# A change to a kernel

A Trainium2 kernel in raw Bass. Each change is traced through the code before it is run; then its result is given, and at the end why.

## The inputs

From the reference program:

~~~python
kernel_name = 'mk_seq_preln_d1_jaxref_r8_3cba2c'
~~~

The reference program's inputs, by name, type and shape:

~~~text
L0_attn_x: float32 [8, 1024, 128]
L0_attn_W_in: float32 [512, 128]
L0_attn_conv_w: float32 [256, 1, 4]
L0_attn_conv_b: float32 [256]
L0_attn_W_x: float32 [32, 256]
L0_attn_W_dt: float32 [16, 256]
L0_attn_b_dt: float32 [16]
L0_attn_A_log: float32 [16]
L0_attn_D: float32 [256]
L0_attn_W_out: float32 [128, 256]
L0_ffn_sW1: float32 [1, 128, 512]
L0_ffn_sb1: float32 [1, 512]
L0_ffn_sW2: float32 [1, 512, 128]
L0_ffn_sb2: float32 [1, 128]
L0_ffn_rW1: float32 [15, 128, 256]
L0_ffn_rb1: float32 [15, 256]
L0_ffn_rW2: float32 [15, 256, 128]
L0_ffn_rb2: float32 [15, 128]
L0_ffn_gW: float32 [128, 15]
L0_ffn_gb: float32 [15]
~~~

## The kernel

This version passes the check below. Parts that the changes do not touch are left out, as marked.

~~~python
from contextlib import ExitStack
import concourse.bass as bass
from concourse import mybir
FP32 = mybir.dt.float32
BF16 = mybir.dt.bfloat16
U32 = mybir.dt.uint32
I32 = mybir.dt.int32
ALU = mybir.AluOpType
ACT = mybir.ActivationFunctionType
AX = mybir.AxisListType
P = 128
NB = 8
L = 1024
C = L // P
# ... lines 15 to 22 left out
K_PARTS = [0, 0, 1, 1, 0, 2]
Q_PARTS = [0, 1, 0, 1, 2, 0]
NCMB = len(K_PARTS)
KR = NCMB * N
NX = 15
NE = 16
TOPK = 3
F = 256
FH = F // P
FS = 512
# ... lines 33 to 39 stand in the diff
QB = 512
NQ = TOK // QB
class Tile:
    def __init__(self, i, c, un):
        self.i, self.c, self.un = i, c, un
    def at(self, per, k):
        return self.i * (self.un * per) + (self.c * per + k)
    def uses(self, bufs, per):
        return self.i * (self.un // bufs * per) + (self.c // bufs + 1) * per
    def next(self, d=1):
# ... lines 50 to 57 stand in the diff
        return self.i + self.c // 2, self.c % 2
def j_at(j):
    at = j.index()
    return slice(at, at + 1) if isinstance(at, int) else bass.ds(at, 1)
def every(eng, prologue, step, count, un):
    prologue()
    for c in range(un):
        step(Tile(0, c, un), 0)
    with eng.Fori(0, (count - 2 * un) // un) as i:
        for c in range(un, 2 * un):
            step(Tile(i, c, un), 0)
    for c in range(count - un, count):
        step(Tile(0, c, un), count - c)
class Batch:
    def __init__(self, i, c):
        self.i, self.c = i, c
    def at(self, per, k):
        return self.i * (2 * per) + (self.c * per + k)
    def uses(self, per):
        return self.i * per + (self.c // 2 + 1) * per
    @property
    def par(self):
        return self.c % 2
    def next(self, d=1):
        return Batch(self.i, self.c + d)
    def index(self):
        return self.i * 2 + self.c
def wait(eng, sem, value):
    if isinstance(value, int) and value <= 0:
        return
    eng.wait_ge(sem, value)
def wait_all(eng, *waits):
    ready = [(s, v if isinstance(v, int) else eng.snap(v)) for s, v in waits]
    for s, v in ready:
        wait(eng, s, v)
def build(nc, d, out):
    ctx, first, second = ExitStack(), ExitStack(), ExitStack()
    with ctx:
        stack = [ctx]
        def sb(name, shape, dt=FP32):
            return stack[0].enter_context(nc.sbuf_tensor(name, shape, dt))
        def pb(name, shape, dt=FP32):
            return ctx.enter_context(nc.psum_tensor(name, shape, dt))
        def sem(name):
            return ctx.enter_context(nc.semaphore(name))
        ident = sb("ident", [P, P]); GK = sb("GK", [P, NB, TOPK, C])
        TROW = sb("TROW", [1, NT], I32); TEXP = sb("TEXP", [1, NT], I32); TTAIL = sb("TTAIL", [1, NE], I32)
        gt = sb("gt", [1, 16]); zt = sb("zt", [P, XW_]); gtp = sb("gtp", [1, 10]); mh1 = sb("mh1", [1, 1])
# ... lines 106 to 112 left out
        gw = sb("gw", [P, NE]); gb = sb("gb", [P, NE]); sb2 = sb("sb2", [P, P]); iota = sb("iota", [P, NE])
        idc = sb("idc", [P, TOPK, C]); ereg = sb("ereg", [P, NE]); tri = sb("tri", [P, P]); tilei = sb("tilei", [1, NT])
# ... lines 115 to 117 left out
        XT = sb("XT", [P, L]); CA = sb("CA", [P, EH, L])
        U = [sb(f"U{k}", [P, EH, L]) for k in range(2)]
        ZS = [sb(f"ZS{k}", [P, EH, L]) for k in range(2)]
        UT = [sb(f"UT{k}", [P, C, E]) for k in range(2)]
        D0 = sb("D0", [P, C, N]); AB = sb("AB", [P, C, N]); LN1 = sb("LN1", [P, C, N]); DEL = sb("DEL", [P, C, N])
        GG = sb("GG", [P, C, N]); DB = sb("DB", [P, C, N]); CT = sb("CT", [P, C, N]); TM = sb("TM", [P, C, N]); M0 = sb("M0", [P, C])
        KE = sb("KE", [P, 2, C, N]); W = sb("W", [P, C * C * N]); EX = sb("EX", [P, LV + 1, P])
        X = sb("X", [P, LV, P]); R = sb("R", [P, LV, P]); PT = sb("PT", [P, 3, LV * P], BF16); PTQ = sb("PTQ", [P, 3, LV * HALF], BF16)
        QF = sb("QF", [P, P]); QM = [sb(f"QM{k}", [P, C, P]) for k in range(2)]
        XK = sb("XK", [KR, C, LV * P], BF16); XQ = sb("XQ", [KR, C, LV * HALF], BF16)
# ... lines 128 to 146 stand in the diff
        second.close()
        stack[0] = ctx
        WD = [pb(f"WD{k}", [P, 1024]) for k in range(2)]
        SM = pb("SM", [P, 512]); PA = pb("PA", [P, CG, P]); PM = [pb(f"PM{k}", [P, 2, CG, HALF]) for k in range(2)]
        dk = nc.dram_tensor("dk", [3, C, N, LV * P], BF16)
        dq = nc.dram_tensor("dq", [3, C, N, LV * HALF], BF16)
        dx2t = nc.dram_tensor("dx2t", [P, NB, L], FP32)
        dacc = nc.dram_tensor("dacc", [NB, C, P, P], FP32)
        dslot = nc.dram_tensor("dslot", [NX * REG + SPARE * P, XW_], FP32)
        dy = nc.dram_tensor("dy", [TOPK * TOK, P], FP32)
        d_st, d_sc, d_z, d_tail = sem("d_stored"), sem("d_dispatched"), sem("d_spare"), sem("d_tails")
        p_x2t, p_lg, p_rk = sem("pe_x2t"), sem("pe_logits"), sem("pe_ranks")
        a_xc, a_x2t, a_ex, a_end = sem("act_xcopies"), sem("act_x2t"), sem("act_gates"), sem("act_end")
        v_ve2, v_xw, v_ids, v_lg, v_mk, v_pos, v_tab, v_zt = [sem("dve_" + x) for x in "var2 xw ids logits masks slots tables zt".split()]
# ... lines 161 to 167 stand in the diff
        d_q = [sem(f"d_block{k}") for k in range(2)]; d_o2 = [sem(f"d_out{k}") for k in range(2)]
        p_s1, p_s2, a_s, v_q = sem("pe_shared_hidden"), sem("pe_shared"), sem("act_shared"), sem("dve_combined")
        g_c2 = sem("pool_acc_first")
        g_rs2, g_acc = sem("pool_rstd2"), sem("pool_acc")
        d_c, d_w, d_r, d_o = sem("d_const"), sem("d_parts_written"), sem("d_parts_read"), sem("d_out")
        d_x = [sem(f"d_x{k}") for k in range(2)]; d_xr = [sem(f"d_xr{k}") for k in range(2)]
        (p_xnt, p_xi, p_z, p_bcd, p_ut, p_dec, p_lv, p_hb, p_a, p_m, p_y, p_out) = [
            sem("pe_" + s) for s in "xnt xi z bcd ut dec lv hb a m y out".split()]
        (a_k, a_xt, a_c0, a_z, a_u, a_hb, a_ut, a_sp, a_ln, a_ke, a_e, a_h, a_m) = [
            sem("act_" + s) for s in "const xt c0 z u hb ut sp ln ke e hi mid".split()]
        (v_k, v_ln, v_ve, v_conv, v_ab, v_g, v_m0, v_w, v_x, v_r, v_l, v_m, v_gate, v_x1, v_c) = [
            sem("dve_" + s) for s in "const ln var conv ab g m0 w x rest lo merge gate x1 chain".split()]
        g_rs, g_dg, g_qm, g_gate, g_c = [sem("pool_" + s) for s in "rstd diag qm gate chain".split()]
# ... lines 181 to 184 left out
        def steps(eng, prologue, step):
# ... lines 186 to 188 left out
            with eng.Fori(0, (NB - 4) // 2) as i:
                step(Batch(i, 2))
                step(Batch(i, 3))
            for b in (NB - 2, NB - 1, NB):
                step(Batch(0, b))
        def has(b):
            if not isinstance(b.i, int):
                return True, True, True
            return b.c < NB - 1, b.c < NB, b.c > 0
        SLOT = {"xnt": 0, "xi0": 1, "xi1": 0, "z0": 1, "z1": 0, "x2t": 1, "ua": 0, "ub": 1, "y0": 0, "lg": 1, "lv": 0, "rk": 1,
                "y1": 0, "out": 1}
        consts = [(ident, "ident"), (onesm, "onesm"), (tlv, "tlv"), (tend, "tend"), (msk, "msk"), (rowmask, "rowmask"),
# ... lines 201 to 205 left out
        def _(sp):
# ... lines 207 to 210 left out
            def parts(n):
                fresh, merged, landed = n.at(1, 1), n.at(4, 0), n.at(32, 32)
                if not isinstance(n.i, int):
# ... lines 214 to 222 left out
            def number(b):
                return b.index() if isinstance(b.i, int) else sp.snap(b.index())
            def load(b):
                at = number(b.next(2))
                sp.wait_ge(v_ln, b.at(1, 1))
                sp.dma_start(XL[b.par][:], xv[at]).then_inc(d_x[b.par], 16)
            def residual(b):
                at = number(b)
                wait(sp, v_x1, b.at(1, -1))
                sp.dma_start(XR[b.par][:], xv[at]).then_inc(d_xr[b.par], 16)
            def store(m):
                at = number(m)
                sp.wait_ge(a_x2t, m.at(1, 1))
                sp.dma_start(dx2t[:, at, :], X2T[:]).then_inc(d_st, 16)
            def store_acc(b):
                at = number(b)
                sp.wait_ge(g_acc, b.at(1, 1))
                sp.dma_start(dacc[at].rearrange("c p e -> p c e"), ACC[:]).then_inc(d_ac, 16)
            def step(b):
                front, back, route = has(b)
                if front and route and not (isinstance(b.i, int) and b.c > NB - 3):
                    load(b)
                if back:
                    residual(b)
                if route:
                    store(b.next(-1))
                if front:
                    parts(b.next())
                if back:
                    store_acc(b)
            def prologue(b):
                sp.wait_ge(v_zt, 1)
                for k in range(SPARE):
                    sp.dma_start(dslot[NX * REG + k * P:NX * REG + (k + 1) * P], zt[:]).then_inc(d_z, 16)
# ... lines 257 to 260 left out
            for e in range(NX):
                at = sp.value_load(TTAIL[0:1, e:e + 1], min_val=0, max_val=NX * REG - P)
                sp.dma_start(dslot[bass.ds(at, P)], zt[:]).then_inc(d_tail, 16)
            sp.wait_ge(v_first, 1)
            sp.wait_ge(p_first, 1)
            sp.wait_ge(a_first, 1)
            sp.wait_ge(d_sc, 16 * TOPK * C * NB)
            sp.wait_ge(d_ac, 16 * NB)
            sp.wait_ge(d_st, 16 * NB)
            for tile, name in ((W1B, "w1b"), (W2, "w2"), (B2, "b2"), (SW1, "sw1"), (SB1, "sb1"), (SW2, "sw2")):
                sp.dma_start(tile[:], d[name]).then_inc(d_e, 16)
            sp.wait_ge(d_tail, 16 * NX)
# ... lines 273 to 280 stand in the diff
                wait_all(sp, (p_s1, q.at(4, -4)), (v_q, q.at(1, -1)))
                k = q.c % 2
                ts = slice(c * 4, c * 4 + 4)
                sp.dma_start(XQB[k][:], dx2t[:, b, c * QB:(c + 1) * QB]).then_inc(d_q[k], 16)
                sp.dma_start(AQ[k][:], dacc[b, ts].rearrange("c p e -> p c e")).then_inc(d_q[k], 16)
                for r in range(TOPK):
                    src = dy.ap().rearrange("(k b c p) e -> k b p c e", k=TOPK, b=NB, p=P)[r, b, :, ts]
                    sp.dma_start(YQ[k][:, r], src).then_inc(d_q[k], 16)
            def block_out(q):
# ... lines 290 to 297 stand in the diff
                block_out(q)
            block_in(Tile(0, 0, 2))
            for c in range(NQ):
                block(Tile(0, c, 2), NQ - c)
            for k in range(2):
                sp.wait_ge(d_o2[k], 16 * (NQ // 2))
        @block.gpsimd
        def _(g):
            g.memset(mhalf[:], -0.5).then_inc(g_c, 1)
            g.memset(mh1[:], 0.0).then_inc(g_c, 1)
            g.wait_ge(g_c, 2)
            def rstd(n):
                g.wait_ge(v_ve, n.at(1, 1))
                g.tensor_tensor(RS[:], VE[:], mhalf[:], ALU.pow).then_inc(g_rs, 1)
            def diag(n):
                g.wait_ge(v_m0, n.at(1, 1))
                wait(g, v_m, n.at(2, 0))
                for k in range(G):
                    g.tensor_tensor(DG[k][:], ident[:].unsqueeze(1).broadcast_to([P, CG, P]),
                                    M0[:, k * CG:(k + 1) * CG].unsqueeze(2).broadcast_to([P, CG, P]), ALU.mult).then_inc(g_dg, 1)
            def qmask(n):
                g.wait_ge(v_x, n.at(1, 1))
                wait(g, p_y, n.at(2, -2))
                g.tensor_tensor(QM[n.par][:], QF[:].unsqueeze(1).broadcast_to([P, C, P]),
                                rowmask[:].unsqueeze(2).broadcast_to([P, C, P]), ALU.mult).then_inc(g_qm, 1)
            def gate(b, k):
                g.wait_ge(v_gate, b.at(2, k + 1))
                sl = slice(k * 512, k * 512 + 512)
                GT = U[b.par]
                g.tensor_tensor(GT[:, :, sl], GT[:, :, sl], ZS[b.par][:, :, sl], ALU.mult).then_inc(g_gate, 1)
            def rstd2(b):
# ... lines 329 to 340 stand in the diff
                g.tensor_tensor(gtp[:, m.par:m.par + 1], mh1[:], mh1[:], ALU.add)
                for k in range(TOPK):
                    for t in range(C):
                        g.indirect_dma_start(dslot.ap(), bass.IndirectOffsetOnAxis(ap=PU[:, k, t:t + 1], axis=0), XW[:, k, t, :], None).then_inc(d_sc, 16)
            def prologue(b):
                rstd(b)
# ... lines 347 to 378 stand in the diff
            a.activation(aneg[:], alog[:], ACT.Exp).then_inc(a_k, 1)
            def wide(sl):
                return WD[sl]
            def front(n, s0):
                a.wait_ge(p_xnt, n.at(1, 1))
                wait(a, p_z, n.at(2, 0))
                a.activation(XT[:], WD[s0][:], ACT.Copy).then_inc(a_xt, 1)
                for h in range(EH):
                    a.wait_ge(p_xi, n.at(2, h + 1))
                    wait(a, a_u, n.at(2, 0))
                    a.activation(CA[:, h], WD[(s0 + 1 + h) % 2][:], ACT.Identity, scale=conv_w[:, h, 3:4], bias=conv_b[:, h:h + 1]).then_inc(a_c0, 1)
# ... lines 390 to 393 left out
            def silus(n, s0):
                for h in range(EH):
                    a.wait_ge(p_z, n.at(2, h + 1))
                    wait(a, g_gate, n.at(2, -2))
                    a.activation(ZS[n.par][:, h], WD[(s0 + 3 + h) % 2][:], ACT.Silu).then_inc(a_z, 1)
                for h in range(EH):
                    a.wait_ge(v_conv, n.at(2, h + 1))
                    wait(a, p_out, n.at(1, -1))
                    a.activation(U[n.par][:, h], CA[:, h], ACT.Silu).then_inc(a_u, 1)
            def ut(n, s5):
                for h in range(2):
                    a.wait_ge(p_ut, n.at(2, h + 1))
                    wait(a, p_y, n.at(2, -2))
                    a.activation(UT[n.par][:, 4 * h:4 * h + 4, :], WD[(s5 + h) % 2][:].rearrange("p (t e) -> p t e", e=E), ACT.Copy).then_inc(a_ut, 1)
# ... lines 408 to 413 left out
            def expo(n, s8):
                a.wait_ge(p_dec, n.at(1, 1))
                wait(a, v_w, n.at(1, 0))
                a.activation(KE[:], SM[:, 0:2 * C * N].rearrange("p (a c n) -> p a c n", a=2, n=N), ACT.Exp).then_inc(a_ke, 1)
                a.wait_ge(p_lv, n.at(1, 1))
                wait(a, v_x, n.at(1, 0))
                a.activation(EX[:], WD[s8][:].rearrange("p (l t) -> p l t", t=P), ACT.Exp).then_inc(a_e, 1)
            def split(n):
                a.wait_ge(v_x, n.at(1, 1))
                wait(a, d_w, n.at(32, 0))
                a.activation(PT[:, 0], X[:].rearrange("p l t -> p (l t)"), ACT.Copy).then_inc(a_h, 1)
# ... lines 425 to 431 stand in the diff
            def x2t(m):
                a.wait_ge(p_x2t, m.at(1, 1))
                wait(a, p_lg, m.at(1, 0))
                wait(a, d_st, m.at(16, 0))
                a.activation(X2T[:], WD[SLOT["x2t"]][:], ACT.Copy).then_inc(a_x2t, 1)
            def gates(m):
                a.wait_ge(v_lg, m.at(1, 1))
                a.activation(DT[:], DT[:], ACT.Exp).then_inc(a_ex, 1)
            def prologue(b):
                front(b, 0); silus(b, 0); ut(b, SLOT["ua"]); soft(b); expo(b, SLOT["lv"]); split(b)
            def step(b):
                front_, back, route = has(b)
                n, m = b.next(), b.next(-1)
                if front_:
                    front(n, 0)
                if back:
# ... lines 448 to 450 left out
                if route:
# ... lines 452 to 454 left out
                if route:
# ... lines 456 to 458 left out
                if back:
                    copies(b)
            steps(a, prologue, step)
            a.wait_ge(a_xc, 2 * NB)
            a.wait_ge(a_ex, NB)
            a.sem_inc(a_first, 1)
            def hidden(j, left):
                a.wait_ge(p_1, j.at(1, 1))
                wait(a, p_2, j.at(1, -1))
                for h in range(FH):
                    x = a.activation(HT[j.c % 2][:, h], WD[1][:, (j.c % 2) * 512 + h * P:(j.c % 2) * 512 + (h + 1) * P], ACT.Gelu,
                                     bias=WS[j.c % 2][:, F + h:F + h + 1])
                x.then_inc(a_g, 1)
            every(a, lambda: None, hidden, NT, UN)
            def shared(q, left):
                for f in range(FS // P):
# ... lines 475 to 477 left out
                    a.activation(HS[q.c % 2][:, f], WD[f // 2][:, (f % 2) * QB:(f % 2 + 1) * QB], ACT.Gelu, bias=SB1[:, f:f + 1]).then_inc(a_s, 1)
            every(a, lambda: None, shared, NQ, 2)
        @block.vector
        def _(v):
# ... lines 482 to 490 left out
            def ln(n):
                v.wait_ge(d_x[n.par], n.uses(16))
                for t in range(C):
                    x = v.bn_stats(ST[:, t], XL[n.par][:, t])
                link(x)
                step_over()
                for t in range(C):
                    x = v.bn_aggr(MV[:, t], ST[:, t])
                link(x)
                wait(v, g_rs, n.at(1, 0))
                v.tensor_scalar(VE[:], MV[:, :, 1], EPS, None, ALU.add).then_inc(v_ve, 1)
                v.wait_ge(g_rs, n.at(1, 1))
                wait(v, p_xnt, n.at(1, 0))
                for t in range(C):
                    x = v.tensor_scalar(XN[:, t], XL[n.par][:, t], MV[:, t, 0:1], RS[:, t:t + 1], ALU.subtract, ALU.mult)
                x.then_inc(v_ln, 1)
            def conv(n, s0):
                for h in range(EH):
                    ps = WD[(s0 + 1 + h) % 2]
                    v.wait_ge(a_c0, n.at(2, h + 1))
                    for k in (2, 1, 0):
                        j = 3 - k
                        x = v.scalar_tensor_tensor(CA[:, h, j:], ps[:, 0:L - j], conv_w[:, h, k:k + 1], CA[:, h, j:], ALU.mult, ALU.add)
# ... lines 514 to 516 left out
            def merge(b, k):
# ... lines 518 to 520 left out
                link(v.tensor_tensor(MT[k][:], PA[:], DG[k][:], ALU.add))
                for l in (3, 2, 1, 0):
# ... lines 523 to 529 left out
                    dt = PM[q][:, (3 - l) % 2].rearrange("p c (k j) -> p (c k) j", j=w)
# ... lines 531 to 534 left out
            def tok_a(n):
                sm = SM[:, 0:C * 3 * N].rearrange("p (c k n) -> p c k n", k=3, n=N)
                v.wait_ge(p_bcd, n.at(1, 1))
                link(v.tensor_tensor(D0[:], sm[:, :, 0], bdt[:].unsqueeze(1).broadcast_to([P, C, N]), ALU.add))
                wait(v, a_ln, n.at(1, 0))
                v.scalar_tensor_tensor(AB[:], D0[:], -1.0, D0[:], ALU.mult, ALU.max).then_inc(v_ab, 1)
            def tok_b(n):
                sm = SM[:, 0:C * 3 * N].rearrange("p (c k n) -> p c k n", k=3, n=N)
                v.wait_ge(a_ln, n.at(1, 1))
                link(v.scalar_tensor_tensor(DEL[:], D0[:], 0.0, LN1[:], ALU.max, ALU.add))
# ... lines 545 to 551 left out
                v.tensor_reduce(M0[:], TM[:], AX.X, ALU.add).then_inc(v_m0, 1)
            def gate(b, k, s):
                v.wait_ge(p_y, b.at(2, k + 1))
                sl = slice(k * 512, k * 512 + 512)
                GT = U[b.par]
                for h in range(EH):
                    x = v.scalar_tensor_tensor(GT[:, h, sl], U[b.par][:, h, sl], dcol[:, h:h + 1], WD[s][:, h * 512:(h + 1) * 512], ALU.mult, ALU.add)
                x.then_inc(v_gate, 1)
# ... lines 560 to 580 left out
            def split(n):
                v.wait_ge(a_h, n.at(1, 1))
                v.tensor_tensor(R[:].rearrange("p l t -> p (l t)"), X[:].rearrange("p l t -> p (l t)"), PT[:, 0], ALU.subtract).then_inc(v_r, 1)
                v.wait_ge(a_m, n.at(1, 1))
                link(v.tensor_tensor(PT[:, 2], R[:].rearrange("p l t -> p (l t)"), PT[:, 1], ALU.subtract))
                for l in range(LV):
                    src = PT[:, :, l * P:(l + 1) * P].rearrange("p q (k a j) -> p q k a j", a=2, j=1 << l)[:, :, :, 1]
                    x = v.tensor_copy(PTQ[:, :, l * HALF:(l + 1) * HALF].rearrange("p q (k j) -> p q k j", j=1 << l), src)
                x.then_inc(v_l, 1)
            def x1(b, s):
                v.wait_ge(p_out, b.at(1, 1))
                v.wait_ge(d_xr[b.par], b.uses(16))
# ... lines 593 to 598 stand in the diff
                    x = v.bn_stats(ST[:, t], X1[:, t])
                link(x)
                step_over()
                for t in range(C):
                    x = v.bn_aggr(MV[:, t], ST[:, t])
# ... lines 604 to 610 stand in the diff
                v.tensor_copy(XW[:, :, :, P], IDR[:]).then_inc(v_ids, 1)
                v.wait_ge(v_ids, b.at(1, 1))
                link(v.tensor_scalar(IDR[:], IDR[:], float(L), None, ALU.add))
            def top(m):
                v.wait_ge(p_lg, m.at(1, 1))
                wait(v, v_pos, m.at(1, 0))
                link(v.tensor_tensor(LG[:], WD[SLOT["lg"]][:, 0:C * NE].rearrange("p (c e) -> p c e", e=NE),
                                     gb[:].unsqueeze(1).broadcast_to([P, C, NE]), ALU.add))
                step_over()
                for t in range(C):
                    x = v.max(MX[:, t], LG[:, t])
                link(x)
                step_over()
                for t in range(C):
                    x = v.max_index(IX[:, t], MX[:, t], LG[:, t])
                link(x)
                mx0 = MX[:, :, 0:1]
                v.tensor_tensor(DT[:, :, 0:NE], LG[:], mx0.broadcast_to([P, C, NE]), ALU.subtract)
                v.tensor_tensor(DT[:, :, NE:], MX[:, :, 0:TOPK], mx0.broadcast_to([P, C, TOPK]), ALU.subtract).then_inc(v_lg, 1)
                link(v.tensor_copy(IXF[:], IX[:, :, 0:TOPK].rearrange("p c k -> p k c")))
                link(v.tensor_tensor(OH[:].rearrange("p k c e -> p (k c) e"), iota[:].unsqueeze(1).broadcast_to([P, TOPK * C, NE]),
                                     IXF[:].rearrange("p k c -> p (k c)").unsqueeze(2).broadcast_to([P, TOPK * C, NE]), ALU.is_equal))
                link(v.tensor_tensor(MKS[:], OH[:, 0], OH[:, 1], ALU.add))
                v.tensor_tensor(MKS[:], MKS[:], OH[:, 2], ALU.add).then_inc(v_mk, 1)
                v.wait_ge(a_ex, m.at(1, 1))
                link(v.tensor_reduce(SE[:], DT[:, :, 0:NE], AX.X, ALU.add))
                link(v.reciprocal(RC[:], SE[:]))
                v.tensor_tensor(GK[:, m.index()], DT[:, :, NE:].rearrange("p c k -> p k c"),
                                RC[:].unsqueeze(1).broadcast_to([P, TOPK, C]), ALU.mult)
            def slots(m):
                v.wait_ge(p_rk, m.at(1, 1))
                rk = WD[SLOT["rk"]][:, 0:2 * C * NE].rearrange("p (a c e) -> p a c e", a=2, e=NE)
                for t in range(C):
                    link(v.tensor_tensor(BT[:, t + 1], BT[:, t], rk[:, 1, t], ALU.add))
                link(v.tensor_tensor(PM_[:], rk[:, 0], BT[:, 0:C], ALU.add))
                link(v.tensor_tensor(OH[:], OH[:], PM_[:].unsqueeze(1).broadcast_to([P, TOPK, C, NE]), ALU.mult))
                link(v.tensor_reduce(PF[:], OH[:], AX.X, ALU.add))
                wait(v, d_sc, m.at(16 * TOPK * C, 0))
                v.tensor_copy(BT[:, 0], BT[:, C])
                v.tensor_copy(PU[:], PF[:]).then_inc(v_pos, 1)
# ... lines 651 to 658 left out
            v.tensor_copy(IDR[:], idc[:]).then_inc(v_k, 1)
            v.tensor_copy(BT[:, 0], ereg[:]).then_inc(v_k, 1)
            v.wait_ge(v_k, 6)
            def prologue(z):
                ln(z); conv(z, 0); ln(z.next()); tok_a(z); tok_b(z); facs(z); split(z)
            NL = {"front": 4 + 1 + 2 + 6 + 1, "back": 8 + 3, "route": 8 + C + 3, "ln": 2}
            def step(b):
                front, back, route = has(b)
                n, m = b.next(), b.next(-1)
                normal = front and not (isinstance(b.i, int) and b.c >= NB - 2)
                if not isinstance(b.i, int):
                    if chain["loop"] is None:
                        chain["base"] = chain["done"] + chain["k"] - NCH * b.c
                    chain["loop"], chain["k"], chain["done"] = b, 0, 0
                elif chain["loop"] is not None:
                    chain["done"], chain["loop"], chain["k"] = chain["base"] + NCH * b.c, None, 0
                if front:
# ... lines 676 to 685 stand in the diff
                    tok_b(n)
# ... lines 687 to 702 stand in the diff
            steps(v, prologue, step)
            v.wait_ge(v_pos, NB)
            cnt, tiles, starts = CN[:, 0], CN[:, 1], CN[:, 2]
            link(v.tensor_tensor(cnt, BT[0:1, 0], ereg[0:1], ALU.subtract))
            link(v.tensor_scalar(cnt, cnt, float(P - 1), None, ALU.add))
            link(v.tensor_copy(CI[:], cnt))
            link(v.tensor_scalar(CI[:], CI[:], 7, None, ALU.arith_shift_right))
            link(v.tensor_copy(tiles, CI[:]))
            link(v.memset(CN[:, 3], 0.0))
            link(v.tensor_tensor_scan(starts, tiles, CN[:, 3], 0.0, ALU.add, ALU.add))
            ti = tilei[:].unsqueeze(2).broadcast_to([1, NT, NX])
            CMP = XK[0:1].rearrange("p c f -> p (c f)").bitcast(FP32)[:, 0:NT * NX].rearrange("p (t e) -> p t e", e=NX)
            link(v.tensor_tensor(CMP, starts[:, 0:NX].unsqueeze(1).broadcast_to([1, NT, NX]), ti, ALU.is_le))
            link(v.tensor_reduce(TF[:, 0], CMP, AX.X, ALU.add))
            link(v.tensor_tensor(CMP, CMP, tiles[:, 0:NX].unsqueeze(1).broadcast_to([1, NT, NX]), ALU.mult))
            link(v.tensor_reduce(TF[:, 1], CMP, AX.X, ALU.add))
            link(v.tensor_tensor(TF[:, 2], tilei[:], TF[:, 1], ALU.subtract))
            link(v.tensor_scalar(TF[:, 2], TF[:, 2], float(P), None, ALU.mult))
            link(v.tensor_scalar(TF[:, 3], TF[:, 0], float(REG), None, ALU.mult))
            link(v.tensor_tensor(TF[:, 2], TF[:, 2], TF[:, 3], ALU.add))
            link(v.tensor_scalar(TF[:, 0], TF[:, 0], float(NX - 1), None, ALU.min))
            v.tensor_copy(TROW[:], TF[:, 2])
            v.tensor_copy(TEXP[:], TF[:, 0])
            v.tensor_copy(TTAIL[:], BT[0:1, 0]).then_inc(v_tab, 1)
            v.wait_ge(v_tab, 1)
            v.sem_inc(v_first, 1)
            v.wait_ge(d_e, 16 * 6)
            def take(j):
                e = v.value_load(TEXP[0:1, j_at(j)], min_val=0, max_val=NX - 1)
# ... lines 732 to 747 stand in the diff
                give(j)
            def first_two():
                take(Tile(0, 0, UN)); take(Tile(0, 1, UN))
            every(v, first_two, tile, NT, UN)
            def combine(q, left):
                b, c = q.pair()
                k = q.c % 2
                v.wait_ge(p_s2, q.at(1, 1))
                v.wait_ge(d_q[k], q.uses(2, 16 * 5))
                wait(v, d_o2[k], q.prior(2, 16))
                T = QB // P
                base = n2[0] if isinstance(q.i, int) and q.c < 4 else None
                def lnk(x):
                    x.then_inc(v_cq, 1)
                    n2[0] += 1
                    v.wait_ge(v_cq, q.at(TOPK, (n2[0] - 1) % TOPK + 1))
                lnk(v.tensor_tensor(OQ[k][:], PA[:], AQ[k][:], ALU.add))
                for r in range(TOPK):
                    for t in range(T):
                        x = v.scalar_tensor_tensor(OQ[k][:, t], YQ[k][:, r, t], GK[:, b, r, c * T + t:c * T + t + 1], OQ[k][:, t], ALU.mult, ALU.add)
                    if r < TOPK - 1:
# ... lines 769 to 773 left out
        def _(t):
# ... lines 775 to 779 left out
            def slot(name, b):
# ... lines 781 to 786 left out
                return WD[k]
            def p1(n):
                ps = slot("xnt", n)
                t.wait_ge(v_ln, n.at(1, 1))
                for c in range(C):
                    x = t.transpose(ps[:, c * P:(c + 1) * P], XN[:, c], ident[:])
# ... lines 793 to 799 left out
            def p2(n, b):
# ... lines 801 to 803 left out
                for c in range(C):
                    for h in range(EH):
                        x = t.matmul(SM[:, c * 3 * N:(c + 1) * 3 * N], U[n.par][:, h, c * P:(c + 1) * P], w_bcd[:, h], start=(h == 0), stop=(h == EH - 1))
                x.then_inc(p_bcd, 1)
                for k in range(2):
                    ps = slot(("ua", "ub")[k], n)
                    for c in range(4):
                        for h in range(EH):
                            o = (c * EH + h) * P
                            x = t.transpose(ps[:, o:o + P], U[n.par][:, h, (4 * k + c) * P:(4 * k + c + 1) * P], ident[:])
                    x.then_inc(p_ut, 1)
            def p3(n):
# ... lines 816 to 823 left out
                t.transpose(SM[:, 2 * P:3 * P], DB[:].rearrange("p c n -> p (c n)"), ident[:])
                t.transpose(SM[:, 3 * P:4 * P], CT[:].rearrange("p c n -> p (c n)"), ident[:]).then_inc(p_dec, 1)
            def states(b):
# ... lines 827 to 829 left out
                for c in range(C - 1):
                    x = t.matmul(SM[:, 0:E], W[:, c * P:(c + 1) * P], UT[b.par][:, c], start=(c == 0), stop=(c == C - 2))
                x.then_inc(p_hb, 1)
            def levels(b, k):
# ... lines 834 to 846 left out
                for q in range(2):
                    for l in (3 - 2 * q, 2 - 2 * q):
                        for cc in range(CG):
                            x = pair(PM[q][:, (3 - l) % 2, cc], k * CG + cc, l, 0, P, 0, HALF)
                    x.then_inc(p_m, 1)
            def ys(b, k):
                ps = slot(f"y{k}", b)
                t.wait_ge(v_m, b.at(2, k + 1))
                t.wait_ge(a_hb, b.at(1, 1))
                t.wait_ge(g_qm, b.at(1, 1))
                for cc in range(CG):
                    c = k * CG + cc
                    for h in range(EH):
                        o = ps[:, h * 512 + cc * P:h * 512 + (cc + 1) * P]
                        t.matmul(o, UT[b.par][:, c, h * P:(h + 1) * P], MT[k][:, cc], start=True, stop=False)
# ... lines 862 to 867 stand in the diff
                    x = t.transpose(ps[:, c * P:(c + 1) * P], XW[:, 0, c, 0:P], ident[:])
                x.then_inc(p_x2t, 1)
            def logits(m):
                t.wait_ge(a_x2t, m.at(1, 1))
                ps = slot("lg", m)
                for c in range(C):
                    x = t.matmul(ps[:, c * NE:(c + 1) * NE], X2T[:, c * P:(c + 1) * P], gw[:], start=True, stop=True)
                x.then_inc(p_lg, 1)
            def ranks(m):
# ... lines 877 to 881 left out
            def outp(b):
                GT = U[b.par]
# ... lines 884 to 889 left out
            def step(b):
                front, back, route = has(b)
                n, m = b.next(), b.next(-1)
                if not isinstance(b.i, int) or b.c == NB - 2:
                    last_use.update({0: ("y1", m), 1: ("out", m)})
                if front:
                    p1(n)
                if back:
                    states(b)
                    levels(b, 0)
                if route:
                    x2t(m)
                if front:
                    p2(n, b)
                if back:
                    ys(b, 0)
                if route:
                    logits(m)
                if back:
                    levels(b, 1)
                if front:
                    p3(n)
                if route:
                    ranks(m)
                if back:
                    ys(b, 1)
                    outp(b)
            def prologue(b):
                p1(b); p2(b, None); p3(b)
            steps(t, prologue, step)
            t.wait_ge(p_rk, NB)
            t.sem_inc(p_first, 1)
# ... lines 922 to 930 stand in the diff
                wait(t, a_g, j.at(1, -1))
                for h in range(FH):
                    o = (j.c % 2) * 512 + h * P
                    x = t.matmul(WD[1][:, o:o + P], WS[j.c % 2][:, h * P:(h + 1) * P], XTT[j.c % 2][:], start=True, stop=True)
                x.then_inc(p_1, 1)
            def down(j):
                e = t.value_load(TEXP[0:1, j_at(j)], min_val=0, max_val=NX - 1)
                t.wait_ge(a_g, j.at(1, 1))
                wait(t, v_y, j.at(1, -1))
                o = PM[j.c % 2][:].rearrange("p a c t -> p (a c t)")[:, 0:P]
                for h in range(FH):
                    x = t.matmul(o, HT[j.c % 2][:, h], W2[:, e, h], start=(h == 0), stop=(h == FH - 1))
                x.then_inc(p_2, 1)
            def tile(j, left):
                if not left or left > 2:
                    turn(j.next(2))
                if left != 1:
                    up(j.next())
                down(j)
            def first_two():
                turn(Tile(0, 0, UN)); turn(Tile(0, 1, UN)); up(Tile(0, 0, UN))
            t.wait_ge(v_pos, NB)
            every(t, first_two, tile, NT, UN)
            def s_up(q):
                t.wait_ge(d_q[q.c % 2], q.uses(2, 16 * 5))
                for f in range(FS // P):
                    wait(t, a_s, q.at(4, f + 1 - 4))
                    t.matmul(WD[f // 2][:, (f % 2) * QB:(f % 2 + 1) * QB], SW1[:, f * P:(f + 1) * P], XQB[q.c % 2][:], start=True, stop=True).then_inc(p_s1, 1)
# ... lines 959 to 965 left out
            def block(q, left):
                if left != 1:
                    s_up(q.next())
                s_down(q)
            t.wait_ge(v_y, NT)
            every(t, lambda: s_up(Tile(0, 0, 2)), block, NQ, 2)
def kernel(**inputs):
# ... lines 973 to 993 left out
    arr = {
        "x": g["x"], "ident": np.eye(128, dtype=f32), "onesm": np.ones((128, 128), f32), "tlv": tl.reshape(128, 1024),
# ... lines 996 to 1000 left out
        "gb": np.broadcast_to(np.concatenate([g["f_gb"], np.full(1, -1e30, f32)]), (128, NE)),
        "sb2": np.broadcast_to(g["f_sb2"], (128, 128)), "iota": np.broadcast_to(np.arange(NE, dtype=f32), (128, NE)),
        "idc": (np.arange(TOPK)[None, :, None] * TOK + np.arange(C)[None, None, :] * P + idx[:, None, None]).astype(f32),
        "ereg": np.broadcast_to(np.arange(NE, dtype=f32) * REG, (128, NE)), "tri": (idx[:, None] < idx[None, :]).astype(f32),
        "tilei": np.arange(NT, dtype=f32)[None],
        "w1b": np.concatenate([g["f_rW1"].transpose(1, 0, 2), g["f_rb1"].reshape(NX, FH, P).transpose(2, 0, 1)], 2),
        "w2": g["f_rW2"].reshape(NX, FH, P, P).transpose(2, 0, 1, 3), "b2": np.broadcast_to(g["f_rb2"], (128, NX, P)),
# ... lines 1008 to 1020 left out
~~~

## The check

Each version is built for the chip and then run in the instruction-level simulator with its race detector on. The run must end, and the outputs must be finite and agree with the reference within bounds. A version can fail by a data race, a semaphore race, a deadlock, NaN or inf, wrong values, a read of memory that it has not written, or a refusal by the build. The simulator fills memory that was never written with NaN and refuses most reads of bytes that still belong to an earlier tile.

## Change 1, to the kernel above

~~~diff
--- before.py
+++ after.py
@@ -33,7 +33,7 @@
 TOK = NB * L
 REG = TOK + P
 XW_ = P + 1
-UN = 4
+UN = 8
 NT = -(-(TOK * TOPK // P + NX) // UN) * UN
 SPARE = NT - TOK * TOPK // P
 SKIP = 30000.0
@@ -50,8 +50,6 @@
         return Tile(self.i, self.c + d, self.un)
     def prior(self, bufs, per):
         return self.i * (self.un // bufs * per) + self.c // bufs * per
-    def back(self):
-        return self.i * (self.un // 2 * 16) + (self.c - 4 + 2) // 2 * 16
     def index(self):
         return self.i * self.un + self.c
     def pair(self):
@@ -128,19 +126,20 @@
         DG = [sb(f"DG{k}", [P, CG, P]) for k in range(G)]
         MT = [sb(f"MT{k}", [P, CG, P]) for k in range(G)]
         HB = sb("HB", [P, E]); X1 = sb("X1", [P, C, P])
-        XW = sb("XW", [P, TOPK, C, XW_]); ACC = sb("ACC", [P, C, P]); X2T = sb("X2T", [P, L]); IDR = sb("IDR", [P, TOPK, C])
+        XWB = [sb(f"XW{k}", [P, TOPK, C, XW_]) for k in range(2)]; ACC = sb("ACC", [P, C, P]); X2T = sb("X2T", [P, L]); IDR = sb("IDR", [P, TOPK, C])
         LG = sb("LG", [P, C, NE]); MX = sb("MX", [P, C, 8]); IX = sb("IX", [P, C, 8], U32); IXF = sb("IXF", [P, TOPK, C])
         DT = sb("DT", [P, C, NE + TOPK]); SE = sb("SE", [P, C]); RC = sb("RC", [P, C])
         OH = sb("OH", [P, TOPK, C, NE]); MKS = sb("MKS", [P, C, NE]); BT = sb("BT", [P, C + 1, NE]); PM_ = sb("PM_", [P, C, NE])
         PF = sb("PF", [P, TOPK, C]); PU = sb("PU", [P, TOPK, C], U32)
-        CN = sb("CN", [1, 6, NE]); CI = sb("CI", [1, NE], I32); TF = sb("TF", [1, 4, NT])
+        CN = sb("CN", [1, 6, NE]); CI = sb("CI", [1, NE], I32)
+        TF = R[0:1].rearrange("p l f -> p (l f)")[:, 0:4 * NT].rearrange("p (k n) -> p k n", k=4)
         stack[0] = second
         first.close()
         W1B = sb("W1B", [P, NX, F + FH]); W2 = sb("W2", [P, NX, FH, P]); B2 = sb("B2", [P, NX, P])
         SW1 = sb("SW1", [P, FS]); SB1 = sb("SB1", [P, FS // P]); SW2 = sb("SW2", [P, FS // P, P])
-        XS = [sb(f"XS{k}", [P, XW_]) for k in range(4)]; ID = [sb(f"ID{k}", [P, 1], U32) for k in range(4)]
+        XS = [sb(f"XS{k}", [P, XW_]) for k in range(UN)]; ID = [sb(f"ID{k}", [P, 1], U32) for k in range(UN)]
         WS = [sb(f"WS{k}", [P, F + FH]) for k in range(2)]; XTT = [sb(f"XTT{k}", [P, P]) for k in range(2)]
-        HT = [sb(f"HT{k}", [P, FH, P]) for k in range(2)]; YT = [sb(f"YT{k}", [P, P]) for k in range(2)]
+        HT = [sb(f"HT{k}", [P, FH, P]) for k in range(2)]; YT = [sb(f"YT{k}", [P, P]) for k in range(UN)]
         XQB = [sb(f"XQB{k}", [P, QB]) for k in range(2)]; AQ = [sb(f"AQ{k}", [P, QB // P, P]) for k in range(2)]
         YQ = [sb(f"YQ{k}", [P, TOPK, QB // P, P]) for k in range(2)]; HS = [sb(f"HS{k}", [P, FS // P, QB]) for k in range(2)]
         OQ = [sb(f"OQ{k}", [P, QB // P, P]) for k in range(2)]
@@ -161,7 +160,7 @@
         d_ac = sem("d_acc")
         v_cq, g_s = sem("dve_combine_chain"), sem("pool_step_over")
         v_first, p_first, g_first, a_first = sem("dve_first_part"), sem("pe_first_part"), sem("pool_first_part"), sem("act_first_part")
-        d_e = sem("d_expert_weights"); d_xs = [sem(f"d_rows{k}") for k in range(4)]; d_ys = [sem(f"d_result{k}") for k in range(2)]
+        d_e = sem("d_expert_weights"); d_xs = [sem(f"d_rows{k}") for k in range(UN)]; d_ys = [sem(f"d_result{k}") for k in range(UN)]
         p_t, p_1, p_2 = sem("pe_rows"), sem("pe_hidden"), sem("pe_result")
         v_id, v_xt, v_ws, v_y = sem("dve_tile_ids"), sem("dve_tile_rows"), sem("dve_tile_weights"), sem("dve_tile_result")
         a_g = sem("act_gelu")
@@ -273,8 +272,8 @@
             sp.wait_ge(d_z, 16 * SPARE)
             def rows(j):
                 at = sp.value_load(TROW[0:1, j_at(j)], min_val=0, max_val=NX * REG + SPARE * P - P)
-                wait_all(sp, (p_t, j.at(1, -3)), (v_id, j.at(1, -3)))
-                sp.dma_start(XS[j.c % 4][:], dslot[bass.ds(at, P)]).then_inc(d_xs[j.c % 4], 16)
+                wait_all(sp, (p_t, j.at(1, 1 - UN)), (v_id, j.at(1, 1 - UN)))
+                sp.dma_start(XS[j.c % UN][:], dslot[bass.ds(at, P)]).then_inc(d_xs[j.c % UN], 16)
             every(sp, lambda: None, lambda j, left: rows(j), NT, UN)
             def block_in(q):
                 b, c = q.pair()
@@ -290,8 +289,8 @@
                 b, c = q.pair()
                 sp.wait_ge(v_q, q.at(1, 1))
                 sp.dma_start(ov[b, :, c * 4:c * 4 + 4], OQ[q.c % 2][:]).then_inc(d_o2[q.c % 2], 16)
-            sp.wait_ge(d_ys[0], 16 * (NT // 2))
-            sp.wait_ge(d_ys[1], 16 * (NT // 2))
+            for k in range(UN):
+                sp.wait_ge(d_ys[k], 16 * (NT // UN))
             def block(q, left):
                 if left != 1:
                     block_in(q.next())
@@ -329,12 +328,14 @@
                 g.wait_ge(v_ve2, b.at(1, 1))
                 g.tensor_tensor(RS[:], VE[:], mhalf[:], ALU.pow).then_inc(g_rs2, 1)
             def acc(b):
+                XW = XWB[b.par]
                 g.wait_ge(v_xw, b.at(1, 1))
                 wait(g, d_ac, b.at(16, 0))
                 g.tensor_tensor(ACC[:], X1[:], XW[:, 0, :, 0:P], ALU.add).then_inc(g_c2, 1)
                 g.wait_ge(g_c2, b.at(1, 1))
                 g.tensor_tensor(ACC[:], ACC[:], sb2[:].unsqueeze(1).broadcast_to([P, C, P]), ALU.add).then_inc(g_acc, 1)
             def dispatch(m):
+                XW = XWB[m.par]
                 g.wait_ge(v_pos, m.at(1, 1))
                 g.wait_ge(a_xc, m.at(2, 2))
                 g.wait_ge(v_ids, m.at(1, 1))
@@ -347,32 +348,31 @@
                 rstd(b.next()); diag(b); qmask(b)
             def step(b):
                 front, back, route = has(b)
+                if front and not (isinstance(b.i, int) and b.c >= NB - 2):
+                    rstd(b.next(2))
                 if front:
                     diag(b.next())
                 if back:
                     gate(b, 0)
                 if front:
                     qmask(b.next())
+                if back:
+                    gate(b, 1)
+                    rstd2(b)
+                    acc(b)
                 if route:
                     dispatch(b.next(-1))
-                if back:
-                    gate(b, 1)
-                    rstd2(b)
-                if front and not (isinstance(b.i, int) and b.c >= NB - 2):
-                    rstd(b.next(2))
-                if back:
-                    acc(b)
             g.wait_ge(d_c, NCONST)
             steps(g, prologue, step)
             def result(j, left):
                 g.wait_ge(v_y, j.at(1, 1))
                 wait(g, g_s, j.at(1, 0))
                 g.tensor_tensor(gtp[:, 2:3], mh1[:], mh1[:], ALU.add).then_inc(g_s, 1)
-                g.indirect_dma_start(dy.ap(), bass.IndirectOffsetOnAxis(ap=ID[j.c % 4][:, 0:1], axis=0), YT[j.c % 2][:], None,
-                                     bounds_check=TOPK * TOK - 1, oob_is_err=False).then_inc(d_ys[j.c % 2], 16)
+                g.indirect_dma_start(dy.ap(), bass.IndirectOffsetOnAxis(ap=ID[j.c % UN][:, 0:1], axis=0), YT[j.c % UN][:], None,
+                                     bounds_check=TOPK * TOK - 1, oob_is_err=False).then_inc(d_ys[j.c % UN], 16)
             every(g, lambda: None, result, NT, UN)
-            g.wait_ge(d_ys[0], 16 * (NT // 2))
-            g.wait_ge(d_ys[1], 16 * (NT // 2))
+            for k in range(UN):
+                g.wait_ge(d_ys[k], 16 * (NT // UN))
         @block.scalar
         def _(a):
             a.wait_ge(d_c, NCONST)
@@ -425,7 +425,7 @@
                 a.wait_ge(v_r, n.at(1, 1))
                 a.activation(PT[:, 1], R[:].rearrange("p l t -> p (l t)"), ACT.Copy).then_inc(a_m, 1)
             def copies(b):
-                g_ = None
+                XW = XWB[b.par]
                 a.wait_ge(v_xw, b.at(1, 1))
                 for k in (1, 2):
                     a.activation(XW[:, k, :, 0:P], XW[:, 0, :, 0:P], ACT.Copy).then_inc(a_xc, 1)
@@ -593,6 +593,7 @@
                 wait(v, g_acc, b.at(1, 0))
                 v.tensor_tensor(X1[:], WD[s][:].rearrange("p (t e) -> p t e", e=P), XR[b.par][:], ALU.add).then_inc(v_x1, 1)
             def ln2(b):
+                XW = XWB[b.par]
                 v.wait_ge(v_x1, b.at(1, 1))
                 step_over()
                 for t in range(C):
@@ -604,7 +605,7 @@
                 link(x)
                 v.tensor_scalar(VE[:], MV[:, :, 1], EPS, None, ALU.add).then_inc(v_ve2, 1)
                 v.wait_ge(g_rs2, b.at(1, 1))
-                wait(v, d_sc, b.at(16 * TOPK * C, 0))
+                wait(v, d_sc, b.at(16 * TOPK * C, -16 * TOPK * C))
                 for t in range(C):
                     x = v.tensor_scalar(XW[:, 0, t, 0:P], X1[:, t], MV[:, t, 0:1], RS[:, t:t + 1], ALU.subtract, ALU.mult)
                 x.then_inc(v_xw, 1)
@@ -676,10 +677,10 @@
                     conv(n, 0)
                 if back:
                     merge(b, 0)
+                if normal:
+                    ln(n.next())
                 if front:
                     tok_a(n)
-                if route:
-                    top(m)
                 if back:
                     merge(b, 1)
                 if front:
@@ -687,16 +688,17 @@
                 if back:
                     gate(b, 0, SLOT["y0"])
                 if route:
-                    slots(m)
+                    top(m)
                 if front:
                     facs(n)
                     split(n)
                 if back:
                     gate(b, 1, SLOT["y1"])
                     x1(b, SLOT["out"])
+                if route:
+                    slots(m)
+                if back:
                     ln2(b)
-                if normal:
-                    ln(n.next())
                 if not isinstance(b.i, int):
                     assert chain["k"] == NCH, chain["k"]
             NCH = sum(NL.values())
@@ -732,16 +734,16 @@
                 wait(v, p_1, j.at(1, -1))
                 wait(v, a_g, j.at(1, -1))
                 v.tensor_copy(WS[j.c % 2][:], W1B[:, e]).then_inc(v_ws, 1)
-                v.wait_ge(d_xs[j.c % 4], j.uses(4, 16))
-                wait(v, d_ys[j.c % 2], j.back())
-                v.tensor_copy(ID[j.c % 4][:], XS[j.c % 4][:, P:]).then_inc(v_id, 1)
+                v.wait_ge(d_xs[j.c % UN], j.uses(UN, 16))
+                wait(v, d_ys[j.c % UN], j.prior(UN, 16))
+                v.tensor_copy(ID[j.c % UN][:], XS[j.c % UN][:, P:]).then_inc(v_id, 1)
                 v.wait_ge(p_t, j.at(1, 1))
                 v.tensor_copy(XTT[j.c % 2][:], WD[0][:, (j.c % 2) * 512:(j.c % 2) * 512 + P]).then_inc(v_xt, 1)
             def give(j):
                 e = v.value_load(TEXP[0:1, j_at(j)], min_val=0, max_val=NX - 1)
                 v.wait_ge(p_2, j.at(1, 1))
-                wait(v, d_ys[j.c % 2], j.prior(2, 16))
-                v.tensor_tensor(YT[j.c % 2][:], PM[j.c % 2][:].rearrange("p a c t -> p (a c t)")[:, 0:P], B2[:, e], ALU.add).then_inc(v_y, 1)
+                wait(v, d_ys[j.c % UN], j.prior(UN, 16))
+                v.tensor_tensor(YT[j.c % UN][:], PM[j.c % 2][:].rearrange("p a c t -> p (a c t)")[:, 0:P], B2[:, e], ALU.add).then_inc(v_y, 1)
             def tile(j, left):
                 if not left or left > 2:
                     take(j.next(2))
@@ -862,6 +864,7 @@
                         x = t.matmul(o, HB[:, h * P:(h + 1) * P], QM[b.par][:, c], start=False, stop=True)
                 x.then_inc(p_y, 1)
             def x2t(m):
+                XW = XWB[m.par]
                 t.wait_ge(v_xw, m.at(1, 1))
                 ps = slot("x2t", m)
                 for c in range(C):
@@ -922,9 +925,9 @@
             t.wait_ge(d_e, 16 * 6)
             t.wait_ge(v_tab, 1)
             def turn(j):
-                t.wait_ge(d_xs[j.c % 4], j.uses(4, 16))
+                t.wait_ge(d_xs[j.c % UN], j.uses(UN, 16))
                 wait(t, v_xt, j.at(1, -1))
-                t.transpose(WD[0][:, (j.c % 2) * 512:(j.c % 2) * 512 + P], XS[j.c % 4][:, 0:P], ident[:]).then_inc(p_t, 1)
+                t.transpose(WD[0][:, (j.c % 2) * 512:(j.c % 2) * 512 + P], XS[j.c % UN][:, 0:P], ident[:]).then_inc(p_t, 1)
             def up(j):
                 t.wait_ge(v_xt, j.at(1, 1))
                 t.wait_ge(v_ws, j.at(1, 1))
~~~

### Trace

1. Hunks in order.
   - `UN` goes from 4 to 8.
   - `back()` is removed.
   - `XW` becomes `XWB[2]`, and `TF` becomes a view of `R`.
   - `XS`, `ID`, `YT`, `d_xs` and `d_ys` grow to `UN` copies.
   - `rows` waits at `1 - UN`, and the final `d_ys` waits count `NT // UN`.
   - Pool `acc` and `dispatch` pick `XW` by parity. The Pool step is reordered: `rstd(b+2)` goes first and `dispatch` last.
   - `result` indexes by `UN`. `copies`, `ln2` and PE `x2t` pick `XW` by parity.
   - `ln2` waits on `d_sc` one batch less.
   - The DVE step is reordered: `ln(n.next())` moves up, `top(m)` goes after `gate(b, 0)`, and `slots(m)` goes after `x1(b)`.
   - `take`, `give` and `turn` index by `UN`.

2. Expert loop counts. TOK is 8192, so TOK*3/128 = 192, plus 15 is 207, rounded up to 208 for `UN` 4 and 8 alike. SPARE stays 16. `every` runs tiles 0..7, then (208-16)/8 = 24 trips over c = 8..15 (tiles 8..199), then 200..207. Each of the eight slots gets 26 uses, and the last waits ask for 16*26. The counts agree.

3. Can a slot be refilled early? `rows(n)` waits for `p_t` and `v_id` at n-7, meaning tiles 0..n-8 are turned and their ids copied. For n = 7 the value is 0 and the wait is skipped, correctly. `take(n)` and `give(n)` wait for `j.prior(UN, 16)`: tile 8 asks 16 and tile 17 asks 32, which is the completion of tile n-8. `take(j+2)` runs before `give(j)` and needs only result j-6, given earlier. `back()` is called on no other printed line. This part holds.

4. `TF` over `R`. EX has LV+1 rows and is filled from 1024 columns of `WD`, so LV = 7 and an `R` row has 896 floats; 4*208 = 832 fit. ACT's last read of `R` is closed by `v.wait_ge(a_m, n.at(1, 1))` in `split`. The overlaying weights load only after SP's `sp.wait_ge(v_first, 1)`, which follows `v_tab`. No conflict.

5. Space. The second `XW` adds 3*8*129*4 = 12384 bytes and `TF` gives back 3328. The full total needs left-out allocations, so it cannot be formed.

6. `XWB` reuse. `ln2(b)` waits `d_sc` at 384*(b-1), so dispatches 0..b-2 are complete. Could dispatch(b-1) help fill that count? Pool issues it after `acc(b)`, which waits `v_xw` from this same `ln2(b)`, so it cannot. `acc(b-2)` is covered by `wait(v, g_acc, b.at(1, 0))` in `x1`. The PE read of batch b-2 precedes `a_x2t`, then logits and ranks. Double buffering is sound.

7. VE and RS with `ln(b+2)` before `ln2(b)`. `ln` waits `g_rs` for its own batch before reading RS, and `ln2` waits `g_rs2`. Pool's new order `rstd(b+2)`, ..., `rstd2(b)` matches DVE's new order. SP issues `load(b)` first in its step, so x(b+2) is on its way. No cycle here.

8. `top(m)` now follows `tok_b(n)`, which waits `a_ln`. Does ACT run `gates(m)`, which waits `v_lg` from `top`, ahead of the producer of `a_ln`? The ACT step lines deciding this are left out, so it stays undecided.

9. `slots(m)` now follows `gate(b, 1, ...)` and `x1(b, SLOT["out"])`. SLOT gives `"rk": 1` and `"out": 1`, so ranks and the out projection share WD[1]. The PE step order is unchanged: `ranks(m)`, `ys(b, 1)`, `outp(b)`. So between writing the ranks into WD[1] and writing the out projection over them, DVE must read the ranks.

10. Run b = 1, m = 0, the first step with both back and route. PE runs `ranks(0)` into WD[1], columns 0..255, and raises `p_rk` to 1. `ys(1,1)` uses WD[0]. `outp(1)` then wants WD[1] again and fills all 1024 columns, since `x1` reads `WD[s][:]` as 8 by 128. The reader of the ranks is `slots(0)`, through `rk = WD[SLOT["rk"]][:, 0:2 * C * NE]`; its finish is marked by `v_pos`. On DVE, `slots(0)` now stands behind `x1(1)`, which begins `v.wait_ge(p_out, b.at(1, 1))`, asking 2. That count comes only after `outp(1)`.

11. Does PE wait for the ranks to be read? The body of `slot` is left out, but `last_use.update({0: ("y1", m), 1: ("out", m)})` shows it tracking the last user of each WD half, "out" on WD[1] included. Its purpose is to wait for the previous user's reader; for "rk" that is `slots`. Then PE waits on DVE's `slots(0)`, DVE waits on `p_out`, and `p_out` waits on PE: a closed circle. Were there no such wait, `outp` would overwrite ranks before `slots` reads them, which would be wrong data or a race. Before the change `slots(m)` came ahead of `gate(b, 1)` and `x1(b)`, so the wait was met.

12. Can another engine break the circle? Pool waits at `gate(1,1)` or `rstd2(1)` for DVE; ACT's `copies(1)` waits `v_xw` from `ln2(1)`, also behind. Nothing else raises `v_pos` or `p_out`. At b = 0 route is false, so the first step gets through.

13. Forecast: the tile-slot and `XWB` edits hold. Moving `slots(m)` behind `x1(b)` makes PE and DVE wait on each other over WD[1] at step 1, on every schedule. Step 8 could add a second cycle of the same class. A race is the alternative only if the unseen `slot` body omits the release wait, which its tracking makes unlikely.

Verdict before the run: it deadlocks (chance of passing: 4 in 100).

### Result

The version deadlocked.

~~~text
DeadlockException: Deadlock detected!
simulate(): machine quiescent with 8 timeline(s) still parked — deadlock:
  Core 0: PE waits for DVE, DVE waits for PE.
  The program has branches, so an instruction said to be still to come may never run.
  Core 0: PE is stuck at I-6148 (EventSemaphore, just before kernel.py:891): dve_slots (Sem116) is 0 and must be >= 1. DVE I-3005 (TensorCopy, kernel.py:651) would add 1, but comes 14 instructions after I-2979, where DVE is stuck; 5 more instructions would add to it.
  Core 0: DVE is stuck at I-2979 (EventSemaphore, just before kernel.py:594): pe_out (Sem181) is 1 and must be >= 2. PE I-6164 (Matmult, kernel.py:891) would add 1, but comes 16 instructions after I-6148, where PE is stuck; 4 more instructions would add to it.
  Core 0: PL is stuck at I-1152 (TensorTensor, kernel.py:329): dve_var2 (Sem111) is 1 and must be >= 2. DVE I-3027 (TensorScalarPtr, kernel.py:606) would add 1, but comes 33 instructions after I-2979, where DVE is stuck; 4 more instructions would add to it.
  Core 0: ACT is stuck at I-2025 (Activation, kernel.py:431): dve_xw (Sem112) is 1 and must be >= 2. DVE I-3036 (TensorScalarPtr, kernel.py:610) would add 1, but comes 41 instructions after I-2979, where DVE is stuck; 4 more instructions would add to it.
  Core 0: SP is stuck at I-154 (DMACopy, kernel.py:239): pool_acc (Sem161) is 1 and must be >= 2. PL I-1157 (TensorTensor, kernel.py:336) would add 1, but comes 3 instructions after I-1152, where PL is stuck; 4 more instructions 
~~~

## Why change 1 failed

Another version passed the same check. Against the failing version:

~~~diff
--- before.py
+++ after.py
@@ -692,11 +692,11 @@
                 if front:
                     facs(n)
                     split(n)
+                if route:
+                    slots(m)
                 if back:
                     gate(b, 1, SLOT["y1"])
                     x1(b, SLOT["out"])
-                if route:
-                    slots(m)
                 if back:
                     ln2(b)
                 if not isinstance(b.i, int):
~~~

The fault is a circular wait over one PSUM buffer. `SLOT` gives `"rk": 1` and `"out": 1`, so the ranks and the out projection both use WD[1]. PE issues `ranks(m)`, then `ys(b, 1)`, then `outp(b)`, and the first matmul of `outp` must wait until DVE has read the ranks. That release is `v_pos`, raised by the last copy of `slots(m)`.

The change put `slots(m)` behind `x1(b, SLOT["out"])`, which begins `v.wait_ge(p_out, b.at(1, 1))`. At b = 1, m = 0, DVE is stuck at I-2979 with `pe_out` at 1, needing 2. PE is stuck at I-6148 with `dve_slots` at 0, needing 1. DVE's I-3005 would raise it, 14 instructions behind the stuck wait; PE's I-6164 would raise `pe_out`, 16 behind its own. Pool, ACT and SP only queue behind this pair.

The deciding rule comes from the code and the message: each engine meets its waits in its own program order.

The repair moves `slots(m)` back ahead of `gate(b, 1, SLOT["y1"])` and `x1`, so `v_pos` rises before DVE needs `p_out`. That cures the cycle, and PE's wait stays. A chip would hang too: the Trainium skill's page on debugging hangs names an unsatisfiable set of semaphore waits as a cause.

The trace in hindsight. The forecast was right. Steps 9 to 11 decided it, and the message confirms step 10's batch and counts: `p_out` asked 2 and held 1, `v_pos` held 0.

Step 11 rested on the left-out body of `slot`, inferring the release wait from `last_use`; the message shows that wait on `dve_slots`.

Step 8's doubt about `gates(m)` and `a_ln` closes: the passing version keeps `top(m)` after `tok_b(n)`, and its repair does not touch it. The same holds for the `XWB`, `TF` and `UN` edits of steps 2 to 7, which the passing version keeps. No run on a chip is shown.

Step 12 holds: Pool stands at the `dve_var2` wait of `rstd2` and ACT at `dve_xw`, both behind DVE.

To carry over. When a consumer is moved later on its engine, list the buffer its read releases and the producer's next user of that buffer. If a wait now ahead of the consumer needs that next user's result, the two engines block each other.
